# A change to a kernel

A Trainium2 kernel in raw Bass. Each change is traced through the code before it is run; then its result is given, and at the end why.

## The inputs

From the reference program:

~~~python
kernel_name = 'mk_gps_d1_gnn_r8_0c1124'
~~~

The reference program's inputs, by name, type and shape:

~~~text
x: float32 [2500, 512]
src: int32 [80000]
dst: int32 [80000]
L0_gnn_W_e: float32 [8, 512, 64]
L0_gnn_W_r: float32 [8, 512, 64]
L0_gnn_a: float32 [8, 320]
L0_mix_W_in: float32 [512, 512]
L0_mix_b_in: float32 [512]
L0_mix_Wq: float32 [64, 32]
L0_mix_Wk: float32 [64, 32]
L0_mix_Wv: float32 [64, 64]
L0_mix_W_out: float32 [512, 512]
L0_mix_b_out: float32 [512]
L0_ffn_gate_w: float32 [8, 512]
L0_ffn_w1: float32 [8, 256, 512]
L0_ffn_w2: float32 [8, 512, 256]
L0_ffn_w3: float32 [8, 256, 512]
L0_ffn_sw1: float32 [256, 512]
L0_ffn_sw2: float32 [512, 256]
~~~

## The kernel

This version passes the check below. Parts that the changes do not touch are left out, as marked.

~~~python
import concourse.bass as bass
from concourse import mybir
from contextlib import ExitStack
F32 = mybir.dt.float32
BF16 = mybir.dt.bfloat16
I32 = mybir.dt.int32
ALU = mybir.AluOpType
ACT = mybir.ActivationFunctionType
AX = mybir.AxisListType
N, E, F, HEADS, D = 2500, 80000, 512, 8, 64
SLICE, EXPERTS, INNER = 32, 8, 256
P = 128
L = 125
NB = N // L
KF = F // P
GROUP = 2
GE = GROUP * P
CHUNKS = P // HEADS
# ... lines 19 to 22 left out
ST = GROUPS * GROUP
EP = ST * P
PIECE = EP // CHUNKS
PT = PIECE // P
ROW_BITS = P.bit_length() - 1
ROW_SETS = -(-E // (P * P))
# ... lines 29 to 32 left out
V_ROWS = GROUPS // V_SETS
# ... lines 34 to 38 left out
TOKEN_TILES = (N + EXPERTS * (P - 1)) // P
TOK_ROWS = TOKEN_TILES * P
# ... lines 41 to 43 left out
EW = F + HEADS
RECS = 4
# ... lines 46 to 48 left out
def linker(eng, sem, base=0):
    count = [0]
    def link(ins):
        count[0] += 1
        ins.then_inc(sem, 1)
        eng.wait_ge(sem, base + count[0])
    link.count = count
# ... lines 56 to 58 left out
        self.reg, self.scale, self.offset = reg, scale, offset
# ... lines 60 to 68 left out
def DS(start, size):
    return bass.ds(start.value() if isinstance(start, Count) else start, size)
def at_least(eng, sem, value):
    if isinstance(value, Count):
        eng.wait_ge(sem, value.value())
    elif not isinstance(value, int) or value > 0:
        eng.wait_ge(sem, value)
def in_turns(eng, turns, steps, bufs):
    last = max(behind for behind, _ in steps)
    assert last <= bufs
    for n in range(2 * bufs):
        for behind, step in steps:
            if n >= behind:
                step(n - behind, (n - behind) % bufs, (n - behind) // bufs)
    with eng.Fori(2, turns) as t:
        for q in range(bufs):
            for behind, step in steps:
                step(Count(t, bufs, q - behind), (q - behind) % bufs, Count(t, 1, (q - behind) // bufs))
    for n in range(turns * bufs, turns * bufs + last):
        for behind, step in steps:
            if n - behind < turns * bufs:
                step(n - behind, (n - behind) % bufs, (n - behind) // bufs)
def make_constants(nc, sb):
    c = {
        "row": sb("iota_row", [P, P], F32), "col": sb("iota_col", [P, 1], F32),
        "rowb": sb("iota_row_bf", [P, P], BF16),
        "ident": sb("ident", [P, P], F32), "identb": sb("ident_bf", [P, P], BF16),
        "tri": sb("tri", [P, P], F32), "ones": sb("ones", [P, P], F32),
        "eps": sb("eps", [P, 1], F32),
# ... lines 98 to 106 left out
def sort_and_project(nc, a, const, edge, group_block, merged, x_sb, space, tab_v, tab_e, tab_parts, parts, parts_in, local_ids):
    ident, ones, eps, row, rowb, identb, tri, col = (const[k] for k in ("ident", "ones", "eps", "row", "rowb", "identb", "tri", "col"))
    with ExitStack() as ctx:
        def sb(name, shape, dt=F32):
            return ctx.enter_context(nc.sbuf_tensor(name, shape, dt))
        def ps(name, shape):
            return ctx.enter_context(nc.psum_tensor(name, shape, F32))
        sems = []
        def sem(name):
            sems.append(ctx.enter_context(nc.semaphore(name)))
            return sems[-1]
# ... lines 118 to 127 left out
        WIDE = ROW_SETS * P
# ... lines 129 to 161 left out
        stats, moments = sb("stats", [L, NB, 6]), sb("moments", [L, NB, 2])
        deviation, rstd = sb("deviation", [L, NB]), sb("rstd", [L, NB])
        xn, xn_t = [sb(f"xn{h}", [L, F]) for h in range(2)], [sb(f"xn_t{h}", [P, KF, L]) for h in range(2)]
        row_v, row_e = [sb(f"row_v{h}", [P, EW]) for h in range(2)], sb("row_e", [P, 2, F])
        squares, rest = sb("squares", [P, 2, F]), sb("rest", [P, 2, F])
# ... lines 167 to 182 left out
        count, zeros = sb("group_count", [P, NB]), sb("no_groups", [P, NB])
# ... lines 184 to 189 left out
        ps_hr, ps_he, ps_xt, ps_qk, ps_sq = (ps(f"ps_{n}", [P, F]) for n in ("hr", "he", "xt", "qk", "sq"))
# ... lines 191 to 214 left out
        TILES_A_PART = NB // X_PARTS
# ... lines 216 to 433 left out
                v.tensor_scalar(edge["dst"][:, :], key_i, KEY - 1, None, ALU.bitwise_and)
                link(v.tensor_copy(source, source_i))
                v.scalar_tensor_tensor(edge["local"][:, :].rearrange("p (v j) -> p v j", j=GROUP), block_row[:, :].unsqueeze(2).broadcast_to([P, GROUPS, GROUP]),
                                       -float(L), source.rearrange("p (v j) -> p v j", j=GROUP), ALU.mult, ALU.add).then_inc(map_done, 1)
            def normalize(t, done):
                v.tensor_scalar(xn[t % 2][:, :], x_sb[:, t, :], moments[:, t, 0:1], rstd[:, t:t + 1], ALU.subtract, ALU.mult).then_inc(done, 1)
# ... lines 440 to 536 left out
        def _(pe):
# ... lines 538 to 599 left out
            def pick_keys():
# ... lines 601 to 604 left out
                for c in range(V_SETS):
                    for j in range(GROUP):
                        place = ps_mirror[0:V_ROWS, c * GE + j * P:c * GE + (j + 1) * P] if c < 2 else ps_plain[0:V_ROWS, 1024 - GE + j * P:1024 - GE + (j + 1) * P]
# ... lines 608 to 727 left out
        def _(act):
# ... lines 729 to 755 left out
            def reverse_rows(m):
                sets, at = sets_of(m), m % 2 * ROW_BITS % 2
                first = ROW_SETS - 1 if last_merge(m) else 0
                act.wait_ge(rows_sorted, m + 1)
                sc.copy(backward[:, first:sets, :], by_row[at][:, first:sets, ::-1]).then_inc(rows_reversed, 1)
            def keep_mirror(m):
                act.wait_ge(lanes_turned, m + 1)
                if last_merge(m):
                    first = (ROW_SETS - 2) * P
                    sc.copy(by_lane[0][:, 0:first], ps_plain[:, 0:first])
                    ins = sc.copy(mirror[:, 0:P], ps_mirror[:, 0:P])
                else:
                    half = sets_of(m) * P // 2
# ... lines 769 to 785 left out
            def part(t, n):
                landed, kept = ((hr_kept, part0_set), (rest1_set, part1_set), (rest2_set, part2_set))[n]
# ... lines 788 to 863 left out
def score_edges(nc, a, const, edge, group_block, tab_v, parts, parts_in, scores, merged, keys, keys_in, local_ids):
    ident, row, col = const["ident"], const["row"], const["col"]
    BUFS, RING, TURN = 3, 6, 12
# ... lines 867 to 870 left out
    with ExitStack() as ctx:
        def sb(name, shape, dt=F32):
            return ctx.enter_context(nc.sbuf_tensor(name, shape, dt))
        def ps(name, shape, dt=F32):
            return ctx.enter_context(nc.psum_tensor(name, shape, dt))
        def sem(name):
            return ctx.enter_context(nc.semaphore(name))
        def sbs(name, shape, dt=F32):
            return [sb(f"{name}{h}", shape, dt) for h in range(BUFS)]
        rows = [sb(f"rows_v{q}", [P, GROUP, EW]) for q in range(RING)]
# ... lines 881 to 889 left out
        ps_w = ps("ps_w", [P, KF, GE])
# ... lines 891 to 894 left out
        expanded, turned, abs_set = sem("expanded"), sem("w_turned"), sem("abs_set")
# ... lines 896 to 934 left out
                                                 bass.IndirectOffsetOnAxis(ap=edge["dst"][:, tile:tile + 1], axis=0)).then_inc(gathered[q], 16)
# ... lines 936 to 997 left out
            def transpose(n, q, turn):
                at_least(pe, differed, n * GROUP + GROUP)
                at_least(pe, abs_set, n)
                for c in range(KF):
                    for j in range(GROUP):
                        ins = nc.tensor.transpose(ps_w[:, c, j * P:(j + 1) * P], w[q % RING][:, j, c * P:(c + 1) * P], ident[:, :])
                ins.then_inc(turned, 1)
# ... lines 1005 to 1033 left out
def softmax_weights(nc, const, scores, keys, keys_in, carry, weights, from_left, sums, denominators):
    with ExitStack() as ctx:
        def sb(name, shape, dt=F32):
            return ctx.enter_context(nc.sbuf_tensor(name, shape, dt))
        def sem(name):
            return ctx.enter_context(nc.semaphore(name))
# ... lines 1040 to 1052 left out
        ps_t = [ctx.enter_context(nc.psum_tensor(f"ps_weight_t{h}", [P, BATCH, P], F32)) for h in range(2)]
# ... lines 1054 to 1057 left out
        turned, kept = [sem(f"weights_turned{h}") for h in range(2)], [sem(f"weights_kept{h}") for h in range(2)]
# ... lines 1059 to 1072 left out
        def _(dve):
# ... lines 1074 to 1104 left out
            for begin, end in stretches:
                at = slice(begin, end)
# ... lines 1107 to 1128 left out
                    ins = nc.tensor.transpose(ps_t[b % 2][:, x, :], alpha[:, (i + x) * P:(i + x + 1) * P], const["ident"][:, :])
                ins.then_inc(turned[b % 2], 1)
def gather_messages(nc, const, edge, group_block, weights, tab_e, sums, denominators):
    row = const["row"]
    BUFS, RING, TURN = 3, 6, 12
    TURNS = GROUPS // TURN
    assert TURNS * TURN == GROUPS and TURN == 2 * RING
    with ExitStack() as ctx:
        def sb(name, shape, dt=F32):
            return ctx.enter_context(nc.sbuf_tensor(name, shape, dt))
        def sem(name):
            return ctx.enter_context(nc.semaphore(name))
        rows = [sb(f"rows_e{q}", [P, GROUP, F]) for q in range(RING)]
# ... lines 1142 to 1164 left out
                                                 bass.IndirectOffsetOnAxis(ap=edge["dst"][:, tile:tile + 1], axis=0)).then_inc(gathered[q], 16)
        @block.vector
        def _(dve):
# ... lines 1168 to 1173 left out
            def weigh(n, q, turn):
# ... lines 1175 to 1181 left out
                v.tensor_tensor(messages[h][:, :, :].rearrange("p j (h d) -> p (j h) d", d=D),
                                rows[q % RING][:, :, :].rearrange("p j (h d) -> p (j h) d", d=D),
                                of_group.unsqueeze(2).broadcast_to([P, PAIR, D]), ALU.mult).then_inc(messages_set, 1)
            def add_up(n, q, turn):
                b = dve.value_load(group_block[0:1, DS(n, 1)], min_val=0, max_val=NB - 1)
                at_least(dve, summed, n + 1)
                at_least(dve, added, n)
                total = sums[:, DS(b, 1), :].rearrange("p o f -> p (o f)")
                v.tensor_tensor(total, ps_sum[q % BUFS][:, :], total, ALU.add)
                den = denominators[:, DS(b, 1), :].rearrange("p o h -> p (o h)")
                v.tensor_tensor(den, ps_den[q % BUFS][:, 0:HEADS], den, ALU.add).then_inc(added, 1)
            in_turns(v, TURNS, ((0, weigh), (2, add_up)), TURN)
        @block.tensor
        def _(pe):
# ... lines 1196 to 1203 left out
                                           start=j == 0, stop=j == GROUP - 1)
                ins.then_inc(summed, 1)
            in_turns(nc.tensor, TURNS, ((0, add_edges),), TURN)
        @block.scalar
        def _(act):
            act.wait_ge(rows_laid, 1)
            def lay_weights(n, q, turn):
                if q % RING == 0:
# ... lines 1212 to 1227 stand in the diff
        def ps(name, shape):
# ... lines 1229 to 1242 stand in the diff
        far = sb("far_iota", [L, EXPERTS])
        routed, running, ahead = sb("routed", [L, NB, EXPERTS]), sb("running", [L, NB, EXPERTS]), sb("ahead_tiles", [L, NB, EXPERTS])
        zeros = sb("zeros_nb", [L, NB])
        tiles_i, tiles_f = sb("tiles_i", [L, EXPERTS], I32), sb("tiles_f", [L, EXPERTS])
        tile_end, tile_start = sb("tile_end", [L, EXPERTS]), sb("tile_start", [L, EXPERTS])
        slot_f = sb("token_slot_f", [L, NB])
        tile_cmp, tile_sum = sb("tile_cmp", [1, TOKEN_TILES, EXPERTS]), sb("tile_sum", [1, TOKEN_TILES])
# ... lines 1250 to 1295 stand in the diff
                sp.dma_start(tab_r[i * per * L:(i + 1) * per * L, :].rearrange("(t p) f -> p t f", p=L), x_sb[:, i * per:(i + 1) * per, :]).then_inc(residual_out, 16)
        @block.gpsimd
        def _(pool):
            nc.gpsimd.memset(fill[:, :], PAD_RECORD).then_inc(s["filled"], 1)
# ... lines 1300 to 1309 stand in the diff
            pool.wait_ge(s["slots_set"], 1)
            for t in range(NB):
                j = t % RECS
                if t >= RECS:
# ... lines 1314 to 1322 stand in the diff
            link = linker(dve, s["link"])
# ... lines 1324 to 1361 stand in the diff
            v.tensor_tensor(ahead[:, :, :], running[:, :, :], routed[:, :, :], ALU.subtract).then_inc(s["prefix_set"], 1)
            dve.wait_ge(s["counted"], 1)
            link(v.tensor_scalar(tiles_i[:, :], ps_total, float(P - 1), None, ALU.add))
            link(v.tensor_scalar(tiles_i[:, :], tiles_i[:, :], P.bit_length() - 1, None, ALU.logical_shift_right))
            link(v.tensor_copy(tiles_f[:, :], tiles_i[:, :]))
            link(v.tensor_tensor_scan(tile_end[:, :], tiles_f[:, :], zeros[:, 0:EXPERTS], 0.0, ALU.add, ALU.add))
            link(v.tensor_tensor(tile_start[:, :], tile_end[:, :], tiles_f[:, :], ALU.subtract))
            dve.wait_ge(s["iotas"], 1)
            link(v.tensor_tensor(tile_cmp[:, :, :], tile_iota[:, :].unsqueeze(2).broadcast_to([1, TOKEN_TILES, EXPERTS]),
                                 tile_start[0:1, :].unsqueeze(1).broadcast_to([1, TOKEN_TILES, EXPERTS]), ALU.is_ge))
            link(v.tensor_reduce(tile_sum[:, :], tile_cmp[:, :, 1:EXPERTS], AX.X, ALU.add))
            v.tensor_copy(tokens["expert"][:, :], tile_sum[:, :])
            link(v.tensor_scalar(tile_start[:, :], tile_start[:, :], float(P), None, ALU.mult))
            link(v.tensor_tensor(candidate[:, :, :], ps_slot.rearrange("p (t e) -> p t e", e=EXPERTS),
                                 tile_start[:, :].unsqueeze(1).broadcast_to(shape), ALU.add))
# ... lines 1377 to 1509 stand in the diff
    with ExitStack() as ctx:
        def sb(name, shape, dt=F32):
            return ctx.enter_context(nc.sbuf_tensor(name, shape, dt))
        def ps(name):
            return ctx.enter_context(nc.psum_tensor(name, [P, F], F32))
        def sem(name):
            return ctx.enter_context(nc.semaphore(name))
        rows, residual = sb("token_rows", [P, F]), sb("residual", [P, F])
        x_t, hidden_t = sb("token_x_t", [P, KF, P]), sb("hidden_t", [P, INNER // P, P])
        gate, hidden, y = sb("swiglu_gate", [P, INNER]), sb("hidden", [P, INNER]), sb("token_y", [P, F])
        ps_t, ps_up, ps_h, ps_y = ps("ps_tx"), ps("ps_up"), ps("ps_hidden"), ps("ps_y")
# ... lines 1521 to 1524 left out
        def _(pool):
            for t in range(TOKEN_TILES + 3):
                if t < TOKEN_TILES:
                    pool.wait_ge(s["turned"], t + 1)
                    nc.gpsimd.indirect_dma_start(rows[:, :], None, tab_x, bass.IndirectOffsetOnAxis(ap=tokens["id"][:, t:t + 1], axis=0)).then_inc(s["gathered"], 16)
                if t == 2:
                    pool.wait_ge(residual_out, 16 * RESIDUAL_STORES)
                if t >= 3:
                    pool.wait_ge(s["y_set"], t - 1)
                if 2 <= t <= TOKEN_TILES + 1:
                    nc.gpsimd.indirect_dma_start(residual[:, :], None, tab_r, bass.IndirectOffsetOnAxis(ap=tokens["id"][:, t - 2:t - 1], axis=0)).then_inc(s["residual_in"], 16)
                if t >= 3:
                    nc.gpsimd.indirect_dma_start(out, bass.IndirectOffsetOnAxis(ap=tokens["place"][:, t - 3:t - 2], axis=0), y[:, :], None,
                                                 bounds_check=N - 1, oob_is_err=False).then_inc(s["y_out"], 16)
            pool.wait_ge(s["y_out"], 16 * TOKEN_TILES)
        @block.vector
        def _(dve):
            v = nc.vector
            for n in ("turned", "h_turned", "hidden_set", "y_set"):
                dve.sem_inc(s[n], 1)
            def activate(t):
                dve.wait_ge(s["tanh_set"], t + 1)
                v.scalar_tensor_tensor(gate[:, :], gate[:, :], 1.0, ps_up[:, 0:INNER], ALU.add, ALU.mult).then_inc(s["gated"], 1)
                dve.wait_ge(s["gated"], t + 1)
                dve.wait_ge(s["h_turned"], t + 1)
                v.tensor_tensor(hidden[:, :], ps_up[:, INNER:2 * INNER], gate[:, :], ALU.mult).then_inc(s["hidden_set"], 1)
            def add_residual(t):
                dve.wait_ge(s["y_done"], t + 2)
# ... lines 1553 to 1564 left out
        def _(pe):
# ... lines 1566 to 1568 left out
            def turn(t):
# ... lines 1570 to 1574 left out
            def up(t):
# ... lines 1576 to 1581 left out
            def turn_hidden(t):
                pe.wait_ge(s["hidden_set"], t + 2)
                pe.wait_ge(s["h_kept"], t + 1)
                for half in range(INNER // P):
                    ins = t_.transpose(ps_h[:, half * P:(half + 1) * P], hidden[:, half * P:(half + 1) * P], ident[:, :])
                ins.then_inc(s["h_turned"], 1)
            def down(t):
                e = expert(t)
                pe.wait_ge(s["h_kept"], t + 2)
                pe.wait_ge(s["y_set"], t + 1)
                for half in range(INNER // P):
                    ins = t_.matmul(ps_y[:, :], hidden_t[:, half, :], ffn["down"][:, DS(e, 1), half, :].rearrange("p o f -> p (o f)"), start=half == 0, stop=half == INNER // P - 1)
                ins.then_inc(s["y_done"], 1)
# ... lines 1595 to 1608 left out
        def _(act):
# ... lines 1610 to 1616 left out
            def tanh(t):
                act.wait_ge(s["up_done"], t + 2)
                act.wait_ge(s["hidden_set"], t + 1)
                sc.activation(gate[:, :], ps_up[:, 0:INNER], ACT.Tanh, scale=0.5).then_inc(s["tanh_set"], 1)
            def keep_hidden(t):
                act.wait_ge(s["h_turned"], t + 2)
                act.wait_ge(s["y_done"], t + 1)
                sc.copy(hidden_t[:, :, :].rearrange("p k n -> p (k n)"), ps_h[:, 0:INNER]).then_inc(s["h_kept"], 1)
# ... lines 1625 to 1634 left out
def program(nc, a, out):
    def dram(name, shape, dt=F32):
        return nc.dram_tensor(name, shape, dt, kind="Internal").ap()
# ... lines 1638 to 1641 left out
    tab_x, tab_r = dram("token_rows_in", [N, F]), dram("residual_rows", [N, F])
    token_lists = [dram(f"token_list{j}", [TOK_ROWS, 1], I32) for j in range(RECS)]
    scores, carry = dram("scores", [KF * HEADS, EP]), dram("carry", [2 * P, 4])
    with ExitStack() as ctx:
        def sb(name, shape, dt=F32):
            return ctx.enter_context(nc.sbuf_tensor(name, shape, dt))
        def sem(name):
            return ctx.enter_context(nc.semaphore(name))
        const = make_constants(nc, sb)
        edge = {"dst": sb("edge_dst", [P, ST], I32), "local": sb("edge_local", [P, ST])}
        group_block = sb("group_block", [1, GROUPS], I32)
        x_sb = sb("x_sb", [L, NB, F])
        assert NB * PARTS * EW <= 2 * (NB * F + CHUNKS * PT * HEADS)
        edge_space, denominators = sb("edge_space", [P, NB * F + CHUNKS * PT * HEADS]), sb("denominators", [L, NB, HEADS])
# ... lines 1656 to 1658 left out
        sums_space = edge_space[:, 0:NB * F]
        weights_space = edge_space[:, NB * F:NB * F + CHUNKS * PT * HEADS]
        weights = weights_space.rearrange("p (c i h) -> p c i h", c=CHUNKS, h=HEADS)
        sums = sums_space[0:L, :].rearrange("p (b f) -> p b f", b=NB)
        keys_in = sem("keys_in")
        with nc.sbuf_tensor("keys", [P, PIECE + 2], I32) as keys:
            score_edges(nc, a, const, edge, group_block, tab_v, parts, parts_in, scores, merged, keys, keys_in, local_ids)
# ... lines 1666 to 1677 stand in the diff
        'L0_ffn_w3', 'L0_ffn_sw1', 'L0_ffn_sw2']
def kernel(**inputs):
    import numpy as _np
    import concourse.bacc as _bacc
    from concourse import mybir as _mybir
    from concourse.bass_utils import run_bass_kernel_spmd as _run
    nc = _bacc.Bacc("TRN2", target_bir_lowering=False, num_devices=1)
# ... lines 1685 to 1693 left out
~~~

## The check

Each version is built for the chip and then run in the instruction-level simulator with its race detector on. The run must end, and the outputs must be finite and agree with the reference within bounds. A version can fail by a data race, a semaphore race, a deadlock, NaN or inf, wrong values, a read of memory that it has not written, or a refusal by the build. The simulator fills memory that was never written with NaN and refuses most reads of bytes that still belong to an earlier tile.

## Change 1, to the kernel above

~~~diff
--- before.py
+++ after.py
@@ -1212,16 +1212,20 @@
                     at_least(act, messages_set, n - RING)
                     nc.scalar.copy(laid[q // RING], tile_weights[:, DS(n * GROUP, RING * GROUP), :].rearrange("p j h -> p (j h)")).then_inc(weights_laid, 1)
             in_turns(nc.scalar, TURNS, ((0, lay_weights),), TURN)
-def route_and_share(nc, a, const, ffn, x_sb, sums, denominators, spare, raw_space, tokens, tab_x, tab_r, residual_out, lists):
+def route_and_share(nc, a, const, ffn, x_sb, sums, denominators, spare, raw_space, idle, tokens, tab_x, tab_r, residual_out, lists):
     ident, tri, ones, row, eps = (const[k] for k in ("ident", "tri", "ones", "row", "eps"))
     IH = INNER // P
-    COUPLES = EXPERTS // 2
-    EARLY = COUPLES // 2
-    PAIRS = NB // 2
-    STAGED = 4
-    MATRICES = 2 + 3 * EXPERTS
-    def first(e):
-        return e * 3 + 2
+    CHUNK = 4
+    NC = NB // CHUNK
+    STAGED, RAWS = 4, 3
+    HG = EXPERTS + INNER
+    LOW = 14
+    BEFORE, AT_COUNT = 6, 11
+    MATRICES = [("L0_ffn_sw1", 0), ("L0_ffn_sw2", 0)]
+    MATRICES += [(name, e) for e in range(EXPERTS) for name in ("L0_ffn_w1", "L0_ffn_w3")] + [("L0_ffn_w2", e) for e in range(EXPERTS)]
+    assert NC * CHUNK == NB
+    def wide(m):
+        return MATRICES[m][0] in ("L0_ffn_sw2", "L0_ffn_w2")
     with ExitStack() as ctx:
         def sb(name, shape, dt=F32):
             return ctx.enter_context(nc.sbuf_tensor(name, shape, dt))
@@ -1229,14 +1233,19 @@
             return ctx.enter_context(nc.psum_tensor(name, shape, F32))
         def sem(name):
             return ctx.enter_context(nc.semaphore(name))
-        raw = [raw_space[:, i * KF * INNER:(i + 1) * KF * INNER] for i in range(3)]
-        gate_rows = sb("gate_rows", [EXPERTS, F])
+        raw = [raw_space[:, i * KF * INNER:(i + 1) * KF * INNER] for i in range(RAWS)]
+        rest = raw_space[:, RAWS * KF * INNER:RAWS * KF * INNER + STAGED * F]
+        staged = [rest[0:L, h * F:(h + 1) * F] for h in range(STAGED)]
+        gate_rows = rest[0:EXPERTS, 0:F]
+        listed = rest[0:TOKEN_TILES, F:F + RECS * P].bitcast(I32).rearrange("p (j x) -> p j x", j=RECS)
+        listed_f = rest[0:TOKEN_TILES, 2 * F:2 * F + P]
+        xn2_t = [one[:, 0:KF * L].rearrange("p (k n) -> p k n", k=KF) for one in idle]
+        hid_low = sb("hidden_low", [L, LOW, HG])
+        hid_high = spare[0:L, 0:(NB - LOW) * HG].rearrange("p (t c) -> p t c", c=HG)
+        shared_t = [sb(f"shared_t{h}", [P, IH, L]) for h in range(2)]
         inverse = sb("inverse", [L, NB * HEADS])
         stats, moments = sb("stats2", [L, NB, 6]), sb("moments2", [L, NB, 2])
         deviation, rstd = sb("deviation2", [L, NB]), sb("rstd2", [L, NB])
-        staged = [spare[0:L, h * F:(h + 1) * F] for h in range(2)] + [sb(f"xn2_tile{h}", [L, F])[:, :] for h in range(2, STAGED)]
-        xn2_t = [spare[:, 2 * F + h * KF * L:2 * F + (h + 1) * KF * L].rearrange("p (k n) -> p k n", k=KF) for h in range(2)]
-        shared_t = [sb(f"shared_t{h}", [P, IH, L]) for h in range(2)]
         logits = sb("logits", [L, NB, EXPERTS])
         best, chosen = sb("best_logit", [L, NB]), sb("chosen", [L, NB])
         is_best, candidate = sb("is_best", [L, NB, EXPERTS]), sb("candidate", [L, NB, EXPERTS])
@@ -1250,46 +1259,42 @@
         tile_iota = sb("tile_iota", [1, TOKEN_TILES])
         fill = sb("token_fill", [P, TOKEN_TILES], I32)
         ids = sb("token_ids", [L, NB], I32)
-        listed = sb("listed", [TOKEN_TILES, RECS, P], I32)
-        listed_f = sb("listed_f", [TOKEN_TILES, P])
         ps_w = [ps(f"ps_weight{i}", [P, F]) for i in range(4)]
         ps_xt = [ps(f"ps_xt2{h}", [P, F]) for h in range(2)]
-        ps_logit, ps_count = ps("ps_logit", [L, F]), ps("ps_count", [P, F])
-        ps_hidden, ps_y = ps_w[0:2], ps_w[2:4]
+        ps_hg = [ps(f"ps_hidden_gate{h}", [P, F]) for h in range(2)]
+        ps_gate, ps_y, ps_h, ps_count = ps_hg[0], ps_hg, ps_xt[::-1], ps_xt[0]
         ps_slot, ps_total = ps_count[0:L, 0:NB * EXPERTS], ps_count[0:L, NB * EXPERTS:NB * EXPERTS + EXPERTS]
         ps_ids = ps_count[:, 256:256 + TOKEN_TILES]
-        names = ("link sums_used var dev staged_set turned kept logits_done prefix_set counted slots_set "
-                 "filled fill_out listed_in listed_set ids_turned iotas gate_in gate_turned gate_kept hidden_done shared_set y_done y_added").split()
+        names = ("link sums_used var dev staged_set turned kept hg_done hg_kept prefix_set counted slots_set filled fill_out listed_in "
+                 "listed_set ids_turned iotas gate_in gate_turned gelu_set h_turned h_kept y_done y_added").split()
         s = {n: sem(f"route_{n}") for n in names}
-        loaded = [sem(f"weights_loaded{i}") for i in range(3)]
+        loaded = [sem(f"weights_loaded{i}") for i in range(RAWS)]
         weights_turned, weights_kept = sem("weights_turned"), sem("weights_kept")
         written = [sem(f"ids_written{j}") for j in range(RECS)]
-        scattered = sem("ids_scattered")
         xn2_out = [sem(f"xn2_out{h}") for h in range(STAGED)]
         block = ctx.enter_context(nc.Block())
+        def hid(t):
+            return hid_low[:, t, :] if t < LOW else hid_high[:, t - LOW, :]
+        def matrices_at(first, last, step, steps):
+            share = last - first
+            return range(first + share * step // steps, first + share * (step + 1) // steps)
         @block.sync
         def _(sp):
-            sp.dma_start(gate_rows[:, :], a["L0_ffn_gate_w"]).then_inc(s["gate_in"], 16)
-            sp.dma_start(raw[0].rearrange("p (i f) -> p i f", f=F), a["L0_ffn_sw1"].rearrange("(i p) f -> p i f", p=P)).then_inc(loaded[0], 16)
-            sp.dma_start(raw[2].rearrange("p (k i) -> p k i", k=KF), a["L0_ffn_sw2"].rearrange("(k p) i -> p k i", p=P)).then_inc(loaded[2], 16)
-            def load(e, begins=False):
-                for i, name in enumerate(("L0_ffn_w1", "L0_ffn_w3", "L0_ffn_w2")):
-                    if begins:
-                        if i != 1:
-                            sp.wait_ge(weights_turned, 1 if i == 0 else 2)
-                    else:
-                        sp.wait_ge(weights_turned, e * 3 + i)
-                    rows = raw[i].rearrange("p (k i) -> p k i", k=KF) if i == 2 else raw[i].rearrange("p (i f) -> p i f", f=F)
-                    sp.dma_start(rows, a[name][DS(e, 1), :, :].rearrange("o (k p) f -> p (o k) f", p=P)).then_inc(loaded[i], 16)
+            sp.dma_start(gate_rows, a["L0_ffn_gate_w"]).then_inc(s["gate_in"], 16)
+            def load(m):
+                name, e = MATRICES[m]
+                if m >= RAWS:
+                    sp.wait_ge(weights_turned, m - RAWS + 1)
+                whole = a[name][e, :, :] if name in ("L0_ffn_w1", "L0_ffn_w2", "L0_ffn_w3") else a[name]
+                rows = raw[m % RAWS].rearrange("p (k i) -> p k i", k=KF) if wide(m) else raw[m % RAWS].rearrange("p (i f) -> p i f", f=F)
+                sp.dma_start(rows, whole.rearrange("(k p) f -> p k f", p=P)).then_inc(loaded[m % RAWS], 16)
+            for m in range(RAWS):
+                load(m)
             sp.wait_ge(s["filled"], 1)
             for one in lists:
                 sp.dma_start(one.rearrange("(p c) o -> p (c o)", c=TOKEN_TILES), fill[:, :]).then_inc(s["fill_out"], 16)
-            load(0, begins=True)
-            with nc.sync.Fori(1, EXPERTS) as e:
-                load(e)
-            sp.wait_ge(scattered, 1)
-            for j, one in enumerate(lists):
-                sp.dma_start(listed[:, j, :], one.rearrange("(c p) o -> c (p o)", p=P)).then_inc(s["listed_in"], 16)
+            for m in range(RAWS, len(MATRICES)):
+                load(m)
             per = NB // RESIDUAL_STORES
             for i in range(RESIDUAL_STORES):
                 sp.wait_ge(s["y_added"], (i + 1) * per)
@@ -1300,10 +1305,9 @@
             nc.gpsimd.iota(ids[:, :], pattern=[[L, NB]], base=0, channel_multiplier=1)
             nc.gpsimd.iota(tile_iota[:, :], pattern=[[1, TOKEN_TILES]], base=0, channel_multiplier=0, allow_small_or_imprecise_dtypes=True).then_inc(s["iotas"], 1)
             pool.wait_ge(s["iotas"], 1)
-            def store(n, q, turn):
-                at_least(pool, s["staged_set"], n + 1)
-                nc.gpsimd.dma_start(tab_x[DS(n * L, L), :], staged[q]).then_inc(xn2_out[q], 16)
-            in_turns(nc.gpsimd, NB // STAGED, ((0, store),), STAGED)
+            for n in range(NB):
+                pool.wait_ge(s["staged_set"], n + 1)
+                nc.gpsimd.dma_start(tab_x[n * L:(n + 1) * L, :], staged[n % STAGED]).then_inc(xn2_out[n % STAGED], 16)
             for q in range(STAGED):
                 pool.wait_ge(xn2_out[q], 16 * (NB // STAGED))
             pool.wait_ge(s["fill_out"], 16 * RECS)
@@ -1314,9 +1318,9 @@
                     pool.wait_ge(written[j], 16 * (t // RECS))
                 nc.gpsimd.indirect_dma_start(lists[j], bass.IndirectOffsetOnAxis(ap=tokens["slot"][:, t:t + 1], axis=0),
                                              ids[:, t:t + 1], None).then_inc(written[j], 16)
-            for j in range(RECS):
+            for j, one in enumerate(lists):
                 pool.wait_ge(written[j], 16 * (NB // RECS))
-            pool.sem_inc(scattered, 1)
+                nc.gpsimd.dma_start(listed[:, j, :], one.rearrange("(c p) o -> c (p o)", p=P)).then_inc(s["listed_in"], 16)
         @block.vector
         def _(dve):
             v = nc.vector
@@ -1324,38 +1328,53 @@
             den = denominators[:, :, :].rearrange("p b h -> p (b h)")
             link(v.tensor_scalar(inverse[:, :], den, 1e-16, None, ALU.add))
             link(v.reciprocal(inverse[:, :], inverse[:, :]))
-            by_head = sums[:, :, :].rearrange("p b (h d) -> p (b h) d", d=D)
-            link(v.tensor_tensor(by_head, by_head, inverse[:, :].unsqueeze(2).broadcast_to([L, NB * HEADS, D]), ALU.mult))
-            link(v.tensor_tensor(x_sb[:, :, :], x_sb[:, :, :], sums[:, :, :], ALU.add))
-            dve.sem_inc(s["sums_used"], 1)
-            for t in range(NB):
-                ins = v.bn_stats(stats[:, t, :], x_sb[:, t, :])
-            link(ins)
-            for t in range(NB):
-                ins = v.bn_aggr(moments[:, t, :], stats[:, t, :])
-            ins.then_inc(s["var"], 1)
-            dve.wait_ge(s["dev"], 1)
-            link(v.reciprocal(rstd[:, :], deviation[:, :]))
-            def normalize(n, q):
-                v.tensor_scalar(staged[q], x_sb[:, DS(n, 1), :].rearrange("p o f -> p (o f)"), moments[:, DS(n, 1), 0:1].rearrange("p a b -> p (a b)"),
-                                rstd[:, DS(n, 1)], ALU.subtract, ALU.mult).then_inc(s["staged_set"], 1)
-            def stage(n, q, turn):
-                at_least(dve, s["turned"], n - STAGED + 1)
-                at_least(dve, xn2_out[q], turn * 16)
-                normalize(n, q)
-            in_turns(v, NB // STAGED, ((0, stage),), STAGED)
+            def tiles(c):
+                return range(c * CHUNK, (c + 1) * CHUNK)
+            def share_out(c):
+                at, heads = slice(c * CHUNK, (c + 1) * CHUNK), slice(c * CHUNK * HEADS, (c + 1) * CHUNK * HEADS)
+                by_head = sums[:, at, :].rearrange("p b (h d) -> p (b h) d", d=D)
+                link(v.tensor_tensor(by_head, by_head, inverse[:, heads].unsqueeze(2).broadcast_to([L, CHUNK * HEADS, D]), ALU.mult))
+            def add_up(c):
+                at = slice(c * CHUNK, (c + 1) * CHUNK)
+                link(v.tensor_tensor(x_sb[:, at, :], x_sb[:, at, :], sums[:, at, :], ALU.add))
+                dve.sem_inc(s["sums_used"], 1)
+                for t in tiles(c):
+                    ins = v.bn_stats(stats[:, t, :], x_sb[:, t, :])
+                link(ins)
+                for t in tiles(c):
+                    ins = v.bn_aggr(moments[:, t, :], stats[:, t, :])
+                ins.then_inc(s["var"], 1)
+            def normalize(c):
+                dve.wait_ge(s["dev"], c + 1)
+                link(v.reciprocal(rstd[:, c * CHUNK:(c + 1) * CHUNK], deviation[:, c * CHUNK:(c + 1) * CHUNK]))
+                if c == 0:
+                    dve.wait_ge(s["gate_turned"], 1)
+                for t in tiles(c):
+                    if t >= STAGED:
+                        dve.wait_ge(s["turned"], t - STAGED + 1)
+                        dve.wait_ge(xn2_out[t % STAGED], 16 * (t // STAGED))
+                    v.tensor_scalar(staged[t % STAGED], x_sb[:, t, :], moments[:, t, 0:1], rstd[:, t:t + 1], ALU.subtract, ALU.mult).then_inc(s["staged_set"], 1)
+            share_out(0)
+            add_up(0)
+            for c in range(NC):
+                if c + 1 < NC:
+                    share_out(c + 1)
+                normalize(c)
+                if c + 1 < NC:
+                    add_up(c + 1)
             shape = [L, NB, EXPERTS]
             iota = row[0:L, 0:EXPERTS].unsqueeze(1).broadcast_to(shape)
-            dve.wait_ge(s["logits_done"], NB)
-            link(v.tensor_copy(logits[:, :, :].rearrange("p t e -> p (t e)"), ps_logit[:, 0:NB * EXPERTS]))
+            link(v.tensor_scalar(far[:, :], row[0:L, 0:EXPERTS], float(EXPERTS), None, ALU.add))
+            link(v.memset(zeros[:, :], 0.0))
+            dve.wait_ge(s["hg_kept"], NB)
+            v.tensor_copy(logits[:, 0:LOW, :], hid_low[:, :, 0:EXPERTS])
+            link(v.tensor_copy(logits[:, LOW:NB, :], hid_high[:, :, 0:EXPERTS]))
             link(v.tensor_reduce(best[:, :], logits[:, :, :], AX.X, ALU.max))
             link(v.tensor_tensor(is_best[:, :, :], logits[:, :, :], best[:, :].unsqueeze(2).broadcast_to(shape), ALU.is_equal))
-            link(v.tensor_scalar(far[:, :], row[0:L, 0:EXPERTS], float(EXPERTS), None, ALU.add))
             link(v.tensor_scalar(is_best[:, :, :], is_best[:, :, :], -float(EXPERTS), None, ALU.mult))
             link(v.tensor_tensor(candidate[:, :, :], is_best[:, :, :], far[:, :].unsqueeze(1).broadcast_to(shape), ALU.add))
             link(v.tensor_reduce(chosen[:, :], candidate[:, :, :], AX.X, ALU.min))
             link(v.tensor_tensor(routed[:, :, :], iota, chosen[:, :].unsqueeze(2).broadcast_to(shape), ALU.is_equal))
-            link(v.memset(zeros[:, :], 0.0))
             for e in range(EXPERTS):
                 ins = v.tensor_tensor_scan(running[:, :, e], routed[:, :, e], zeros[:, :], 0.0, ALU.add, ALU.add)
             link(ins)
@@ -1377,133 +1396,161 @@
             link(v.tensor_tensor(candidate[:, :, :], candidate[:, :, :], routed[:, :, :], ALU.mult))
             link(v.tensor_reduce(slot_f[:, :], candidate[:, :, :], AX.X, ALU.add))
             v.tensor_copy(tokens["slot"][:, :], slot_f[:, :]).then_inc(s["slots_set"], 1)
-            def stage_again(n, q, turn):
-                at_least(dve, s["turned"], n + (NB - 1))
-                normalize(n, q)
-            def add_shared(n, q, turn):
-                at_least(dve, s["y_done"], n + 1)
-                tile = x_sb[:, DS(n, 1), :].rearrange("p o f -> p (o f)")
-                v.tensor_tensor(tile, ps_y[q][0:L, :], tile, ALU.add).then_inc(s["y_added"], 1)
-            for q in range(STAGED):
-                dve.wait_ge(xn2_out[q], 16 * (NB // STAGED))
-            in_turns(v, PAIRS, ((0, stage_again), (2, add_shared)), 2)
+            for t in range(NB):
+                dve.wait_ge(s["y_done"], t + 1)
+                v.tensor_tensor(x_sb[:, t, :], ps_y[t % 2][0:L, :], x_sb[:, t, :], ALU.add).then_inc(s["y_added"], 1)
             dve.wait_ge(s["listed_in"], 16 * RECS)
-            link(v.tensor_tensor(listed_f[:, :], listed[:, 0, :], listed[:, 1, :], ALU.min))
+            link(v.tensor_tensor(listed_f, listed[:, 0, :], listed[:, 1, :], ALU.min))
             for j in range(2, RECS):
-                link(v.tensor_tensor(listed_f[:, :], listed_f[:, :], listed[:, j, :], ALU.min))
-            v.tensor_scalar(listed_f[:, :], listed_f[:, :], float(N), None, ALU.min).then_inc(s["listed_set"], 1)
+                link(v.tensor_tensor(listed_f, listed_f, listed[:, j, :], ALU.min))
+            v.tensor_scalar(listed_f, listed_f, float(N), None, ALU.min).then_inc(s["listed_set"], 1)
             dve.wait_ge(s["ids_turned"], 1)
             v.tensor_copy(tokens["place"][:, :], ps_ids)
             v.tensor_scalar(tokens["id"][:, :], ps_ids, float(N - 1), None, ALU.min)
         @block.tensor
         def _(pe):
             t_ = nc.tensor
-            def turn_matrix(m, i, pair, loads):
-                pe.wait_ge(loaded[i], loads * 16)
-                at_least(pe, weights_kept, m - 1)
+            def turn_matrix(m):
+                pe.wait_ge(loaded[m % RAWS], 16 * (m // RAWS + 1))
+                if m >= 2:
+                    pe.wait_ge(weights_kept, m - 1)
                 for half in range(IH):
                     for k in range(KF):
-                        at = k * INNER + half * P if i == 2 else half * F + k * P
-                        ins = t_.transpose(ps_w[2 * pair + half][:, k * P:(k + 1) * P], raw[i][:, at:at + P], ident[:, :])
+                        at = k * INNER + half * P if wide(m) else half * F + k * P
+                        ins = t_.transpose(ps_w[2 * (m % 2) + half][:, k * P:(k + 1) * P], raw[m % RAWS][:, at:at + P], ident[:, :])
                 ins.then_inc(weights_turned, 1)
-            def turn_couple(c):
-                for n in range(2 * 3):
-                    e, i = c * 2 + n // 3, n % 3
-                    turn_matrix(first(e) + i, i, n % 2, e + (1 if i == 1 else 2))
-            def turn_tile(n, q, done):
-                at_least(pe, s["staged_set"], n + (done + 1))
-                at_least(pe, s["kept"], n + (done - 1))
+            def turn_tile(t):
+                pe.wait_ge(s["staged_set"], t + 1)
+                if t >= 2:
+                    pe.wait_ge(s["kept"], t - 1)
                 for k in range(KF):
-                    ins = t_.transpose(ps_xt[q % 2][:, k * L:(k + 1) * L], staged[q][:, k * P:(k + 1) * P], ident[0:L, 0:L])
+                    ins = t_.transpose(ps_xt[t % 2][:, k * L:(k + 1) * L], staged[t % STAGED][:, k * P:(k + 1) * P], ident[0:L, 0:L])
                 ins.then_inc(s["turned"], 1)
-            def gate(n, q, turn):
-                at_least(pe, s["kept"], n + 1)
+            def hidden_and_gate(t):
+                pe.wait_ge(s["kept"], t + 1)
+                if t >= 2:
+                    pe.wait_ge(s["hg_kept"], t - 1)
                 for k in range(KF):
-                    ins = t_.matmul(ps_logit[:, DS(n * EXPERTS, EXPERTS)], xn2_t[q % 2][:, k, :], ffn["gate"][:, k, :], start=k == 0, stop=k == KF - 1)
-                ins.then_inc(s["logits_done"], 1)
+                    ins = t_.matmul(ps_hg[t % 2][0:L, 0:HG], xn2_t[t % 2][:, k, :], ffn["gate_up"][:, k, :], start=k == 0, stop=k == KF - 1)
+                ins.then_inc(s["hg_done"], 1)
+            def turn_hidden(t):
+                pe.wait_ge(s["gelu_set"], t + 1)
+                if t == 1:
+                    pe.wait_ge(s["slots_set"], 1)
+                if t >= 2:
+                    pe.wait_ge(s["h_kept"], t - 1)
+                for half in range(IH):
+                    ins = t_.transpose(ps_h[t % 2][:, half * L:(half + 1) * L], hid(t)[:, EXPERTS + half * P:EXPERTS + (half + 1) * P], ident[0:L, 0:L])
+                ins.then_inc(s["h_turned"], 1)
+            def down(t):
+                pe.wait_ge(s["h_kept"], t + 1)
+                if t >= 2:
+                    pe.wait_ge(s["y_added"], t - 1)
+                for half in range(IH):
+                    ins = t_.matmul(ps_y[t % 2][0:L, :], shared_t[t % 2][:, half, :], ffn["shared_down"][:, half, :], start=half == 0, stop=half == IH - 1)
+                ins.then_inc(s["y_done"], 1)
             pe.wait_ge(s["gate_in"], 16)
             for k in range(KF):
-                ins = t_.transpose(ps_count[:, k * EXPERTS:(k + 1) * EXPERTS], gate_rows[:, k * P:(k + 1) * P], ident[0:EXPERTS, 0:EXPERTS])
+                ins = t_.transpose(ps_gate[:, k * EXPERTS:(k + 1) * EXPERTS], gate_rows[:, k * P:(k + 1) * P], ident[0:EXPERTS, 0:EXPERTS])
             ins.then_inc(s["gate_turned"], 1)
-            turn_matrix(0, 0, 0, 1)
-            turn_matrix(1, 2, 1, 1)
-            with t_.Fori(0, EARLY) as c:
-                turn_couple(c)
-            pe.wait_ge(s["gate_kept"], 1)
-            def turn_first(n, q, turn):
-                turn_tile(n, q, 0)
-            in_turns(t_, NB // STAGED, ((0, turn_first), (1, gate)), STAGED)
-            turn_couple(EARLY)
+            for m in range(BEFORE):
+                turn_matrix(m)
+            for t in range(NB + 1):
+                if t < NB:
+                    turn_tile(t)
+                if t >= 1:
+                    hidden_and_gate(t - 1)
+                if t < NB:
+                    for m in matrices_at(BEFORE, AT_COUNT, t, NB):
+                        turn_matrix(m)
+            for m in range(AT_COUNT, AT_COUNT + 3):
+                turn_matrix(m)
             pe.wait_ge(s["prefix_set"], 1)
             t_.matmul(ps_slot, tri[0:L, 0:L], routed[:, :, :].rearrange("p t e -> p (t e)"), start=True, stop=False)
             t_.matmul(ps_slot, ones[0:L, 0:L], ahead[:, :, :].rearrange("p t e -> p (t e)"), start=False, stop=True)
             t_.matmul(ps_total, ones[0:L, 0:L], running[:, NB - 1, :], start=True, stop=True).then_inc(s["counted"], 1)
-            with t_.Fori(EARLY + 1, COUPLES) as c:
-                turn_couple(c)
-            pe.wait_ge(weights_kept, MATRICES)
-            def turn_again(n, q, turn):
-                turn_tile(n, q, NB)
-            def hidden(n, q, turn):
-                at_least(pe, s["kept"], n + (NB + 1))
-                at_least(pe, s["shared_set"], n - 1)
-                for c in range(IH):
-                    for k in range(KF):
-                        ins = t_.matmul(ps_hidden[q][:, c * L:(c + 1) * L], ffn["shared_up"][:, k, c * P:(c + 1) * P], xn2_t[q][:, k, :],
-                                        start=k == 0, stop=k == KF - 1)
-                ins.then_inc(s["hidden_done"], 1)
-            def down(n, q, turn):
-                at_least(pe, s["shared_set"], n + 1)
-                at_least(pe, s["y_added"], n - 1)
-                for c in range(IH):
-                    ins = t_.matmul(ps_y[q][0:L, :], shared_t[q][:, c, :], ffn["shared_down"][:, c, :], start=c == 0, stop=c == IH - 1)
-                ins.then_inc(s["y_done"], 1)
-            in_turns(t_, PAIRS, ((1, hidden), (0, turn_again), (2, down)), 2)
+            for t in range(NB + 1):
+                if t < NB:
+                    turn_hidden(t)
+                if t >= 1:
+                    down(t - 1)
+                if t < NB:
+                    for m in matrices_at(AT_COUNT + 3, len(MATRICES), t, NB):
+                        turn_matrix(m)
             pe.wait_ge(s["listed_set"], 1)
-            t_.transpose(ps_ids, listed_f[:, :], ident[0:TOKEN_TILES, 0:TOKEN_TILES]).then_inc(s["ids_turned"], 1)
+            t_.transpose(ps_ids, listed_f, ident[0:TOKEN_TILES, 0:TOKEN_TILES]).then_inc(s["ids_turned"], 1)
         @block.scalar
         def _(act):
             sc = nc.scalar
-            def keep_matrix(m, pair, places, halve=False):
+            def keep_matrix(m):
+                name, e = MATRICES[m]
                 act.wait_ge(weights_turned, m + 1)
-                for half, place in enumerate(places):
-                    bank = ps_w[2 * pair + half][:, :]
-                    bank = bank if len(place.shape) == 2 else bank.rearrange("p (k n) -> p k n", k=KF)
-                    ins = sc.activation(place, bank, ACT.Copy, scale=0.5) if halve else sc.copy(place, bank)
+                if name == "L0_ffn_w2" and e == 0:
+                    act.wait_ge(s["sums_used"], NC)
+                for half in range(IH):
+                    bank = ps_w[2 * (m % 2) + half][:, :]
+                    columns = bank.rearrange("p (k n) -> p k n", k=KF)
+                    if name == "L0_ffn_w2":
+                        ins = sc.activation(ffn["down"][:, e, half, :], bank, ACT.Copy, scale=0.5)
+                    elif name == "L0_ffn_sw2":
+                        ins = sc.copy(ffn["shared_down"][:, half, :], bank)
+                    elif name == "L0_ffn_sw1":
+                        ins = sc.copy(ffn["gate_up"][:, :, EXPERTS + half * P:EXPERTS + (half + 1) * P], columns)
+                    else:
+                        at = (name == "L0_ffn_w3") * INNER + half * P
+                        ins = sc.copy(ffn["up"][:, :, e, at:at + P], columns)
                 ins.then_inc(weights_kept, 1)
-            def keep_couple(c):
-                for n in range(2 * 3):
-                    e, i = c * 2 + n // 3, n % 3
-                    if i == 2:
-                        keep_matrix(first(e) + i, n % 2, [ffn["down"][:, DS(e, 1), half, :].rearrange("p o f -> p (o f)") for half in range(IH)], True)
-                    else:
-                        at = [i * INNER + half * P for half in range(IH)]
-                        keep_matrix(first(e) + i, n % 2, [ffn["up"][:, :, DS(e, 1), x:x + P].rearrange("p k o n -> p k (o n)") for x in at])
+            def deviate(c):
+                act.wait_ge(s["var"], c + 1)
+                at = slice(c * CHUNK, (c + 1) * CHUNK)
+                sc.activation(deviation[:, at], moments[:, at, 1], ACT.Sqrt, bias=eps[0:L, 0:1]).then_inc(s["dev"], 1)
+            def keep_tile(t):
+                act.wait_ge(s["turned"], t + 1)
+                if t >= 2:
+                    act.wait_ge(s["hg_done"], t - 1)
+                sc.copy(xn2_t[t % 2], ps_xt[t % 2][:, 0:KF * L].rearrange("p (k n) -> p k n", k=KF)).then_inc(s["kept"], 1)
+            def keep_hidden_and_gate(t):
+                act.wait_ge(s["hg_done"], t + 1)
+                if t == LOW:
+                    act.wait_ge(s["sums_used"], NC)
+                sc.copy(hid(t), ps_hg[t % 2][0:L, 0:HG]).then_inc(s["hg_kept"], 1)
+            def gelu(t):
+                act.wait_ge(s["hg_kept"], t + 1)
+                one = hid(t)[:, EXPERTS:HG]
+                sc.activation(one, one, ACT.Gelu).then_inc(s["gelu_set"], 1)
+            def keep_turned(t):
+                act.wait_ge(s["h_turned"], t + 1)
+                if t >= 2:
+                    act.wait_ge(s["y_done"], t - 1)
+                sc.copy(shared_t[t % 2][:, :, :], ps_h[t % 2][:, 0:IH * L].rearrange("p (c n) -> p c n", c=IH)).then_inc(s["h_kept"], 1)
             act.wait_ge(s["gate_turned"], 1)
-            sc.copy(ffn["gate"][:, :, :], ps_count[:, 0:KF * EXPERTS].rearrange("p (k e) -> p k e", k=KF)).then_inc(s["gate_kept"], 1)
-            keep_matrix(0, 0, [ffn["shared_up"][:, :, half * P:(half + 1) * P] for half in range(IH)])
-            keep_matrix(1, 1, [ffn["shared_down"][:, half, :] for half in range(IH)])
-            act.wait_ge(s["sums_used"], 1)
-            with sc.Fori(0, EARLY) as c:
-                keep_couple(c)
-            act.wait_ge(s["var"], 1)
-            sc.activation(deviation[:, :], moments[:, :, 1], ACT.Sqrt, bias=eps[0:L, 0:1]).then_inc(s["dev"], 1)
-            def keep_tile(n, q, turn):
-                at_least(act, s["turned"], n + 1)
-                at_least(act, s["logits_done"], n - 1)
-                sc.copy(xn2_t[q % 2][:, :, :], ps_xt[q % 2][:, 0:KF * L].rearrange("p (k n) -> p k n", k=KF)).then_inc(s["kept"], 1)
-            def keep_again(n, q, turn):
-                at_least(act, s["turned"], n + (NB + 1))
-                at_least(act, s["hidden_done"], n - 1)
-                sc.copy(xn2_t[q][:, :, :], ps_xt[q][:, 0:KF * L].rearrange("p (k n) -> p k n", k=KF)).then_inc(s["kept"], 1)
-            def gelu(n, q, turn):
-                at_least(act, s["hidden_done"], n + 1)
-                at_least(act, s["y_done"], n - 1)
-                sc.activation(shared_t[q][:, :, :], ps_hidden[q][:, 0:IH * L].rearrange("p (c n) -> p c n", c=IH), ACT.Gelu).then_inc(s["shared_set"], 1)
-            in_turns(sc, NB // STAGED, ((0, keep_tile),), STAGED)
-            with sc.Fori(EARLY, COUPLES) as c:
-                keep_couple(c)
-            act.wait_ge(s["logits_done"], NB)
-            in_turns(sc, PAIRS, ((1, gelu), (0, keep_again)), 2)
+            sc.copy(ffn["gate_up"][:, :, 0:EXPERTS], ps_gate[:, 0:KF * EXPERTS].rearrange("p (k e) -> p k e", k=KF))
+            for m in range(2):
+                keep_matrix(m)
+            for m in range(2, BEFORE):
+                keep_matrix(m)
+            deviate(0)
+            for t in range(NB + 1):
+                if t < NB:
+                    keep_tile(t)
+                if t >= 1:
+                    keep_hidden_and_gate(t - 1)
+                if t < NB:
+                    for m in matrices_at(BEFORE, AT_COUNT, t, NB):
+                        keep_matrix(m)
+                    if t % CHUNK == CHUNK - 1 and t + 1 < NB:
+                        deviate((t + 1) // CHUNK)
+            for m in range(AT_COUNT, AT_COUNT + 3):
+                keep_matrix(m)
+            gelu(0)
+            gelu(1)
+            for t in range(NB + 1):
+                if t < NB:
+                    keep_turned(t)
+                    if t + 2 < NB:
+                        gelu(t + 2)
+                    for m in matrices_at(AT_COUNT + 3, len(MATRICES), t, NB):
+                        keep_matrix(m)
 def run_experts(nc, const, ffn, tokens, tab_x, tab_r, residual_out, out):
     ident = const["ident"]
     LAST = TOKEN_TILES - 1
@@ -1666,12 +1713,12 @@
             softmax_weights(nc, const, scores, keys, keys_in, carry, weights, sums_space[:, 0:PIECE], sums, denominators)
         gather_messages(nc, const, edge, group_block, weights, tab_e, sums, denominators)
         ffn = {"up": sb("up_t", [P, KF, EXPERTS, 2 * INNER]), "down": sums_space[:, 0:EXPERTS * INNER // P * F].rearrange("p (e i f) -> p e i f", e=EXPERTS, f=F),
-               "shared_up": sb("shared_up_t", [P, KF, INNER]), "shared_down": sb("shared_down_t", [P, INNER // P, F]),
-               "gate": sb("gate_t", [P, KF, EXPERTS])}
+               "gate_up": sb("gate_up_t", [P, KF, EXPERTS + INNER]), "shared_down": sb("shared_down_t", [P, INNER // P, F])}
+        idle = [edge["local"][:, :], edge["dst"][:, :].bitcast(F32)]
         tokens = {"slot": sb("token_slot", [L, NB], I32), "expert": sb("token_expert", [1, TOKEN_TILES], I32), "id": sb("token_id", [P, TOKEN_TILES], I32),
                   "place": sb("token_place", [P, TOKEN_TILES], I32)}
         residual_out = sem("residual_out")
-        route_and_share(nc, a, const, ffn, x_sb, sums, denominators, sums_space[:, EXPERTS * INNER // P * F:NB * F], weights_space, tokens, tab_x, tab_r, residual_out, token_lists)
+        route_and_share(nc, a, const, ffn, x_sb, sums, denominators, sums_space[:, EXPERTS * INNER // P * F:NB * F], weights_space, idle, tokens, tab_x, tab_r, residual_out, token_lists)
         run_experts(nc, const, ffn, tokens, tab_x, tab_r, residual_out, out)
 _INS = ['x', 'src', 'dst', 'L0_gnn_W_e', 'L0_gnn_W_r', 'L0_gnn_a', 'L0_mix_W_in', 'L0_mix_b_in', 'L0_mix_Wq',
         'L0_mix_Wk', 'L0_mix_Wv', 'L0_mix_W_out', 'L0_mix_b_out', 'L0_ffn_gate_w', 'L0_ffn_w1', 'L0_ffn_w2',
~~~

### Trace

1. The diff, hunk by hunk.
- Signature and constants: `idle` is new, with `CHUNK = 4`, `NC = 5`, `RAWS = 3`, `HG = 264`, `LOW = 14`, and a `MATRICES` list of 2 + 16 + 8 = 26.
- Buffers: `staged`, `gate_rows`, `listed` and `listed_f` move into `rest`; `xn2_t` moves into `idle`; `hid_low` and `hid_high` are new.
- PSUM: `ps_hg` replaces `ps_logit` and the separate count bank; `ps_y`, `ps_h`, `ps_count` and `ps_gate` are aliases.
- Sync and Pool: static loads; Pool now reads the lists back.
- Vector: chunked residual and statistics, no second staging, static shared add.
- PE and Act: static interleaving; hidden and gate come from one matmul; Gelu is in place in SBUF.
- Caller: `gate_up` replaces `shared_up` and `gate`; `idle` is `edge["local"]` and `edge["dst"]`.

2. Do the views fit? `GROUPS` is a multiple of 12, and `PIECE` a multiple of 128 makes `ST` a multiple of 16. The `GROUPS` definition is left out. Covering 80000 edges with 20 partly filled blocks suggests 336, so `ST` = 672 and `PT` = 42. `weights_space` is then 16*42*8 = 5376 words. Raw plus rest takes 3072 + 2048 = 5120. `idle` tiles have 672 words against 500. `hid_high` takes 6*264 = 1584 of 2048. `listed` takes 27 partitions and 512 words, exactly `staged[1]`.

3. SBUF total. Growth is `hid_low` 14784 plus `gate_up` 4224, less `gate_rows` 2048, two xn2 tiles 4096, `listed` 2048, `listed_f` 512, `gate` 128, `shared_up` 4096: net +6080 bytes. The large live items are `x_sb` 40960, `edge_space` 62464, `up_t` 65536, edge arrays 5376, `shared_down` 4096, `gate_up` 4224, `hid_low` 14784, `shared_t` 2000. They sum to 199440. Printed constants add about 2570; `group_block`, `denominators` and tokens about 2390. The remaining small route tensors add about 7000. The result is near 211400, against about 208 KiB usable by the Trainium skill's SBUF page. About 1.5 KB remains, while constants and program allocations are partly left out. The sum fits on printed lines, but cannot be closed.

4. PSUM is 4 + 2 + 2 = 8 banks. The widest output, `ps_hg[t % 2][0:L, 0:HG]`, is 1056 bytes, inside one bank.

5. Are weights overwritten in `raw`? `load(m)` waits `weights_turned >= m - 2`: load(3) needs matrix 0 turned, load(25) needs 23 turned through matrix 22. PE waits `16 * (m // RAWS + 1)`, so m=25 wants 144 on `loaded[1]`, its ninth load. The previous load on that semaphore has landed before its matrix was turned, so increments do not mix.

6. Weight layout. sw1 rows enter as two 512-wide pieces, `half * F + k * P`, and transpose to columns `EXPERTS + half * P`. sw2 and w2 use `k * INNER + half * P` with four pieces. w3 lands at `INNER + half * P`; w2 keeps scale 0.5. These match the removed places.

7. The gate copy lost `gate_kept`. PE's `hidden_and_gate(0)` waits `kept >= 1`, from an Act instruction issued after the gate copy and matrix 0 copies. The Act queue is strict FIFO by the PSUM page. Matrix 0 also reports through `weights_kept`, which PE waits at turn_matrix(2), before `ps_hg[0]` is rewritten. That orders the bank and the weights.

8. `gate_rows` shares bytes with `staged[0]`. Vector has `if c == 0: dve.wait_ge(s["gate_turned"], 1)` before writing. Closed.

9. Staging ring. Tile 4 waits `turned >= 1` and `xn2_out[0] >= 16`; tile 19 waits `turned >= 16` and `xn2_out[3] >= 64`. Store 19 cannot have issued yet, as `staged_set` 20 comes after. Pool's final wait is 16*5 = 80 for each slot.

10. Vector chunks. Does normalize read unready moments? `dev >= c + 1` follows Act's wait `var >= c + 1`. rstd is linked. share_out(c+1) touches another chunk of `sums`. `sums_used` rises only after the linked add, so 5 means all reads of `sums` ended. Act waits for 5 at `t == LOW` for `hid_high`, and at w2 expert 0 for `down`.

11. Cycle question for the first loop. Act at t=3 runs keep_tile(3), keep_hidden_and_gate(2), keep_matrix(6), deviate(1). Vector reaches add_up(1) after normalize(0), which needs no `turned`. For the late trip, Act at t=15 waits `sums_used` 5; add_up(4) follows normalize(3), whose tile 15 needs `turned` 12, already passed. Last trip t=20 runs only hidden_and_gate(19). No cycle. Matrices 6 to 10 fall at t = 3, 7, 11, 15, 19 on both engines.

12. Double buffers. keep_tile(2) waits `hg_done >= 1`; turn_tile(2) waits `kept >= 1`; hidden_and_gate(2) waits `hg_kept >= 1`. Each frees the right half.

13. Bank aliases. `ps_count` is `ps_xt[0]`. `prefix_set` follows Vector's `hg_kept >= 20`, which follows all Act copies from `ps_xt` and `ps_hg`. `ps_h[0]` is `ps_xt[1]`, free then. turn_hidden(1) writes `ps_xt[0]` and has `pe.wait_ge(s["slots_set"], 1)`, after Vector's last `ps_slot` read. `ps_ids` is written after down(19) waited `h_kept >= 20`. No bank conflict.

14. Accumulation flags. `ps_total` opens with start in the bank of `ps_slot`, clearing bits only after that group's stop matmul; data stays. Right.

15. Second loop. Act runs gelu(0), gelu(1), then keep_turned(t), gelu(t+2). PE turn_hidden(1) needs `gelu_set` 2, given. keep_turned(2) waits `y_done` 1 from down(0), issued in PE trip 1. down(2) waits `y_added` 1. Matrices 14 to 25 spread 12 over 20 trips, at most one each, in equal order. Vector reaches the adds after `slots_set`, which needs only prior PE work. It ends.

16. Does Gelu race with Vector's logits copy? Vector reads columns 0:8, Act writes 8:264. Bytes are disjoint, although the strided patterns interleave. The copy after it is linked before the reduce.

17. Pool's list reads. Each `written[j]` reaches 80 before its DMA. Pool has waited `xn2_out` and `slots_set`; the latter implies all PE turns from `staged[1]`. `listed_f`, over `staged[2]`, is written after `listed_in` 64. Ordered.

18. Operands. hid tile [125,128] with a 125-wide identity gives [128,125]; `shared_t` and `shared_down` contract 128 twice. Bitcasts keep 4-byte widths. DMAs touch only SBUF and DRAM.

19. No fault is found. The riskiest new access is turn_hidden(1) onto the count bank, closed by the `slots_set` wait. What stays open is the SBUF margin near 1.5 KB. The forecast is a pass, with a build refusal for space as the main alternative.

Verdict before the run: it passes the check (chance of passing: 80 in 100).

### Result

The version passed the check. It also gave the right result on a Trainium2 chip.

## Why change 1 passed

A near version failed with a data race:

~~~text
PsumBankConflict: PSUM bank conflict (core 0): Activation READ(ps_xt21) and the earlier PE WRITE(ps_xt21) both use PSUM bank 5, partitions 0-31, and nothing orders them: the earlier instruction is PE instruction #11413 and engine Activation is only synchronized with PE instructions through #11411.
Prior Instruction I-15467 :  PE Matmult out=[dt.float32@ps_xt21_set+381:[[512, 128], [1, 125]]] in=[dt.float32@ident_set:[[128, 125], [1, 125]], dt.float32@hidden_low_set+400:[[3696, 125], [1, 128]]] start_tensor_calc=True stop_tensor_calc=True is_transpose=True tile_size=(128, 128) tile_position=(0, 0)  update:S[route_h_turned]++1
[cut]
~~~

From that version to this one:

~~~diff
--- before.py
+++ after.py
@@ -1263,5 +1263,5 @@
         ps_xt = [ps(f"ps_xt2{h}", [P, F]) for h in range(2)]
         ps_hg = [ps(f"ps_hidden_gate{h}", [P, F]) for h in range(2)]
-        ps_gate, ps_y, ps_h, ps_count = ps_hg[0], ps_hg, ps_xt[1], ps_xt[0]
+        ps_gate, ps_y, ps_h, ps_count = ps_hg[0], ps_hg, ps_xt[::-1], ps_xt[0]
         ps_slot, ps_total = ps_count[0:L, 0:NB * EXPERTS], ps_count[0:L, NB * EXPERTS:NB * EXPERTS + EXPERTS]
         ps_ids = ps_count[:, 256:256 + TOKEN_TILES]
@@ -1436,9 +1436,10 @@
             def turn_hidden(t):
                 pe.wait_ge(s["gelu_set"], t + 1)
+                if t == 1:
+                    pe.wait_ge(s["slots_set"], 1)
                 if t >= 2:
                     pe.wait_ge(s["h_kept"], t - 1)
                 for half in range(IH):
-                    at = (t % 2) * (F // 2) + half * L
-                    ins = t_.transpose(ps_h[:, at:at + L], hid(t)[:, EXPERTS + half * P:EXPERTS + (half + 1) * P], ident[0:L, 0:L])
+                    ins = t_.transpose(ps_h[t % 2][:, half * L:(half + 1) * L], hid(t)[:, EXPERTS + half * P:EXPERTS + (half + 1) * P], ident[0:L, 0:L])
                 ins.then_inc(s["h_turned"], 1)
             def down(t):
@@ -1522,6 +1523,5 @@
                 if t >= 2:
                     act.wait_ge(s["y_done"], t - 1)
-                at = (t % 2) * (F // 2)
-                sc.copy(shared_t[t % 2][:, :, :], ps_h[:, at:at + IH * L].rearrange("p (c n) -> p c n", c=IH)).then_inc(s["h_kept"], 1)
+                sc.copy(shared_t[t % 2][:, :, :], ps_h[t % 2][:, 0:IH * L].rearrange("p (c n) -> p c n", c=IH)).then_inc(s["h_kept"], 1)
             act.wait_ge(s["gate_turned"], 1)
             sc.copy(ffn["gate_up"][:, :, 0:EXPERTS], ps_gate[:, 0:KF * EXPERTS].rearrange("p (k e) -> p k e", k=KF))
~~~

The easiest place to break was the second PE/Act pipeline. PE's `turn_hidden(t + 1)` may run while Act's `keep_turned(t)` is reading, because `turn_hidden` waits on `h_kept` only from `t >= 2`, and then for `t - 1`. The near version kept both trips in one bank, `ps_xt[1]`, at `at = (t % 2) * (F // 2) + half * L`.

Its message names a PE write at `ps_xt21_set+381`. That is 256 + 125, trip 1's second half. The source offset `hidden_low_set+400` is 264 + 8 + 128, which confirms t = 1. The Activation read is synchronized only through PE #11411, while the write is #11413. The read is likely `keep_turned(0)`. The columns were disjoint, but the bank and partitions 0-31 were shared. The message shows that rule, and the Trainium skill's PSUM page agrees: engines must be kept apart by bank and quadrant, not by address.

Here `ps_xt[::-1]` and `ps_h[t % 2]` put adjacent trips in different banks, and `h_kept >= t - 1` frees a bank before trip t rewrites it. Trip 1 now lands in `ps_xt[0]`, which is also `ps_count`. The added `pe.wait_ge(s["slots_set"], 1)` puts it after Vector's last `ps_slot` read.

The trace in hindsight. The forecast was right. Step 13 came nearest: it set out the `ps_h` aliases and closed the count bank with `slots_set`. It never tested Act reading trip t while PE writes trip t + 1, and step 12 covered only the first loop's buffers, so the danger the near version hit was left unexamined.

Step 15 is false in "needs only prior PE work": before `slots_set`, Vector also waits on Act's `hg_kept` at 20 and on Pool's `iotas`. Neither makes a cycle.

Step 4 is false in calling `ps_hg[t % 2][0:L, 0:HG]` the widest output: `down` writes `ps_y[t % 2][0:L, :]`, 512 fp32 or 2048 bytes, which fills a bank exactly and so still fits.

Steps 2 and 3 rest on a guessed `GROUPS` of 336. Step 3's sum recounts to about 211400 of about 212,800 bytes with constants partly unseen; the passed build settles that it fits, though not the exact margin.

To carry over. When a PSUM double buffer is re-aliased, check that the trip one engine writes and the trip another may still read are in different banks or quadrants, or are ordered by a wait, since disjoint columns do not separate them. Then check what else uses the newly aliased bank.
